# A change to a kernel

A Trainium2 kernel in Tile. Each change is traced through the code before it is run; then its result is given, and at the end why.

## The inputs

From the reference program:

~~~python
kernel_name = 'mk_conv_seq_d4_conv_nchw192_4d2840'
~~~

The reference program's inputs, by name, type and shape:

~~~text
x: float32 [4, 192, 64, 64]
L0_conv_gamma1: float32 [192]
L0_conv_beta1: float32 [192]
L0_conv_gamma2: float32 [192]
L0_conv_beta2: float32 [192]
L0_conv_temperature: float32 [6, 1, 1]
L0_conv_w_qkv: float32 [576, 192]
L0_conv_w_proj: float32 [192, 192]
L0_conv_w_p: float32 [18, 192, 3, 3]
L0_conv_b_p: float32 [18]
L0_conv_w_d: float32 [192, 192, 3, 3]
L0_conv_w_fc1: float32 [192, 768]
L0_conv_b_fc1: float32 [768]
L0_conv_w_fc2: float32 [768, 192]
L0_conv_b_fc2: float32 [192]
L1_conv_g_w: float32 [96, 192]
L1_conv_g_b: float32 [96]
L1_conv_theta_w: float32 [96, 192]
L1_conv_theta_b: float32 [96]
L1_conv_phi_w: float32 [96, 192]
L1_conv_phi_b: float32 [96]
L1_conv_W_w: float32 [192, 96]
L1_conv_W_b: float32 [192]
L2_conv_n1g: float32 [192]
L2_conv_n1b: float32 [192]
L2_conv_qkv_w: float32 [576, 192]
L2_conv_qkv_b: float32 [576]
L2_conv_temp: float32 [6, 1, 1]
L2_conv_rpb: float32 [225, 6]
L2_conv_proj_w: float32 [192, 192]
L2_conv_proj_b: float32 [192]
L2_conv_hft_w: float32 [192, 1, 3, 3]
L2_conv_hft_b: float32 [192]
L2_conv_n2g: float32 [192]
L2_conv_n2b: float32 [192]
L2_conv_fc1_w: float32 [768, 192]
L2_conv_fc1_b: float32 [768]
L2_conv_sgn_g: float32 [384]
L2_conv_sgn_b: float32 [384]
L2_conv_sg_w: float32 [384, 1, 3, 3]
L2_conv_sg_b: float32 [384]
L2_conv_fc2_w: float32 [192, 384]
L2_conv_fc2_b: float32 [192]
L3_conv_w1: float32 [48, 192]
L3_conv_gamma: float32 [48]
L3_conv_beta: float32 [48]
L3_conv_running_mean: float32 [48]
L3_conv_running_var: float32 [48]
L3_conv_w2: float32 [1728, 48]
L3_conv_b2: float32 [1728]
L3_conv_bias: float32 [192]
~~~

## The kernel

This version passes the check below. Parts that the changes do not touch are left out, as marked.

~~~python
from contextlib import ExitStack
import numpy as np
import concourse.bass as bass
import concourse.tile as tile
from concourse import mybir
from concourse.masks import make_identity
from concourse._compat import with_exitstack
F32 = mybir.dt.float32
I32 = mybir.dt.int32
AF = mybir.ActivationFunctionType
ALU = mybir.AluOpType
AX = mybir.AxisListType
PSUM = bass.MemoryType.PSUM
DRAM = bass.MemoryType.DRAM
# ... lines 15 to 22 stand in the diff
NT = 33
XNW = WP * WP + 4
MID = WP + 1
TROWS = 35 * 128
RING = 11
GATHER_STEPS = NT * 9 + 12
TAPS = [(0, 1), (2, 3), (4, 5), (6, 7), (8,)]
QN, G, EXTRA = 256, 4, 2
NQ, NG = HW // QN, HW // 128 // G
WS, STRIDE, PAD = 8, 6, 3
NWIN = 11
SW = STRIDE * NWIN + 2
WG = 4
_V96 = [
    ("l0_g1", 1), ("l0_b1", 1), ("l0_g2", 1), ("l0_b2", 1), ("l0_bfc2", 1), ("l0_temp", 1),
# ... lines 38 to 48 left out
def conv_seq_kernel(ctx: ExitStack, tc: tile.TileContext, a, out: bass.AP):
# ... lines 50 to 54 left out
    stats = ctx.enter_context(pool_of(name="stats", bufs=2))
    dram = ctx.enter_context(pool_of(name="tables", bufs=1, space=DRAM))
    def const(shape, name):
        return wpool.tile(shape, F32, tag=name, name=name)
    def load(name, shape, src):
        t = const(shape, name)
        nc.sync.dma_start(out=t, in_=src)
        return t
    n96 = sum(2 * n for _, n in _V96) + len(_V96_ONE)
    v96 = load("v96", [P, n96], a["v96"])
    V = {}
    at = 0
    for name, n in _V96:
        V[name] = v96[:, at : at + 2 * n].rearrange("p (k n) -> p k n", k=2)
        at += 2 * n
    for name in _V96_ONE:
        V[name] = v96[:, at : at + 1]
        at += 1
    def halves(name, pool=None):
        return halves_of(name, a[name].rearrange("(k p) n -> p k n", p=P), pool or wpool)
    def halves_of(name, src, pool):
        t = pool.tile(list(src.shape), F32, tag=name, name=name)
        nc.sync.dma_start(out=t, in_=src)
        return t
    def thick(name, m, pool):
        t = pool.tile([128, m, a[name].shape[1]], F32, tag=name, name=name)
        nc.sync.dma_start(out=t, in_=a[name].rearrange("(m p) n -> p m n", p=128))
        return t
    ident = const([128, 128], "ident")
# ... lines 84 to 89 stand in the diff
    nc.gpsimd.memset(ones, 1.0)
    spread = const([128, 4, 128], "spread")
    nc.gpsimd.memset(spread, 0.0)
    for j in range(4):
        nc.gpsimd.memset(spread[32 * j : 32 * j + 1, j, :], 1.0)
    eps = const([128, 1], "eps")
    nc.gpsimd.memset(eps, 1e-5)
    headmask = const([P, P], "headmask")
    nc.gpsimd.memset(headmask, NEG)
# ... lines 99 to 106 stand in the diff
        t = const(list(src.shape), name)
# ... lines 108 to 114 stand in the diff
        for name, m, n in _V128:
            V[name] = v128[:, at : at + m * n].rearrange("p (m n) -> p m n", m=m)
            at += m * n
        yield
        thetaT, phiT, gT = (late(n, a[n].rearrange("(k p) n -> p k n", p=P)) for n in ("thetaT", "phiT", "gT"))
        wW = late("wW", a["wW"])
        yield
        qkvT = const([P + 1, 2, 3 * C], "qkvT")
        in_turn(nc.sync.dma_start(out=qkvT[:P], in_=a["qkvT"].rearrange("(k p) n -> p k n", p=P)))
        in_turn(nc.sync.dma_start(out=qkvT[P : P + 1, 1, :], in_=a["qkvb"]))
        yield
        def folded(name, gamma, beta, bias_):
            n = a[name].shape[1]
            to = dram.tile([P, 2, n], F32, tag=f"scaled_{name}", name=f"scaled_{name}")
            b2 = const([128, n // 128], f"bias_{name}")
            with pool_of(name="fold", bufs=1) as fp, pool_of(name="foldps", bufs=1, space=PSUM) as pp:
                w = fp.tile([P, 2, n], F32, tag="w", name=f"w_{name}")
                in_turn(nc.sync.dma_start(out=w, in_=a[name].rearrange("(k p) n -> p k n", p=P)))
                p = pp.tile([128, n // 128], F32, tag="p", name=f"p_{name}")
                for m in range(n // 128):
                    for k in range(2):
                        nc.tensor.matmul(
                            p[:, m : m + 1], lhsT=w[:, k, bass.ts(m, 128)], rhs=beta[:, k], start=k == 0, stop=k == 1
                        )
                nc.vector.tensor_tensor(b2, p, bias_.rearrange("p m n -> p (m n)"), ALU.add)
                for k in range(2):
                    nc.vector.tensor_scalar_mul(w[:, k, :], w[:, k, :], gamma[:, k])
# ... lines 142 to 147 stand in the diff
        yield
        with pool_of(name="foldq", bufs=1, space=PSUM) as pp:
            p = pp.tile([128, 2, 512], F32, tag="p", name="p_qkv")
            n = 3 * C // 2
            for u in range(2):
                for k in range(2):
                    nc.tensor.matmul(
                        p[P : P + 1, u, 0:n], lhsT=V["l2_n1b"][:, k], rhs=qkvT[:P, k, bass.ts(u, n)], start=k == 0, stop=k == 1
                    )
            row = qkvT[P : P + 1, 1, :].rearrange("p (u n) -> p u n", u=2)
            nc.vector.tensor_tensor(row, row, p[P : P + 1, :, 0:n], ALU.add)
            for k in range(2):
                nc.vector.tensor_scalar_mul(qkvT[:P, k, :], qkvT[:P, k, :], V["l2_n1g"][:, k])
        yield
        outb = const([P, 2], "outb")
        with pool_of(name="outb", bufs=1, space=PSUM) as pp:
            p = pp.tile([P, 2], F32, tag="outb", name="pob")
            for h in range(2):
                nc.tensor.matmul(p[:, h : h + 1], lhsT=wW[:, bass.ts(h, P)], rhs=V["l1_gb"], start=True, stop=True)
            nc.vector.tensor_tensor(outb, p, V["l1_Wb"].rearrange("p k n -> p (k n)"), ALU.add)
        yield
        bias = const([128, 3, 2, WS * WS], "bias")
        N1 = 2 * WS - 1
        with pool_of(name="rpb", bufs=1) as rp:
            shifted = rp.tile([WS, HEADS, N1 * N1], F32, tag="shifted", name="shifted")
            n = N1 * N1 - WS + 1
            for iy in range(WS):
                in_turn(nc.sync.dma_start(
# ... lines 176 to 178 left out
            for e in range(HEADS):
                for ix in range(WS):
                    rows = shifted[:, e, :].rearrange("p (r c) -> p r c", c=N1)[:, WS - 1 - ix : 2 * WS - 1 - ix, 0:WS]
                    in_turn(nc.sync.dma_start(out=bias[WS * ix : WS * ix + WS, e % 3, e // 3, :], in_=rows))
                yield
        in_turn(nc.sync.dma_start(out=bias[64:128], in_=bias[0:64]))
        v48 = late("v48", a["v48"])
        yield
        headsel = const([128, 2, P], "headsel")
        nc.gpsimd.memset(headsel, 0.0)
        for h in range(2):
            for e in range(3):
                row = P + 2 * e + h
                in_turn(nc.sync.dma_start(out=headsel[row : row + 1, h, bass.ts(e, 32)], in_=ones[0:1, 0:32]))
        yield
        sel6 = const([128, 32], "sel6")
        for c in range(0, 32, HEADS):
            n = min(HEADS, 32 - c)
            in_turn(nc.sync.dma_start(out=sel6[P : P + HEADS, c : c + n], in_=ident[0:HEADS, 0:n]))
    def diagonals(name, w, m, taps, pool):
        p = w.shape[0]
        t = pool.tile([p, m, len(taps), p], F32, tag=f"diag_{name}", name=f"diag_{name}")
        for k in range(m):
            for j, tap in enumerate(taps):
# ... lines 203 to 205 left out
    with pool_of(name="zero", bufs=1) as zp:
        zero = zp.tile([128, 4 * C], F32, tag="zero", name="zero")
        nc.gpsimd.memset(zero, 0.0)
        for i in range(2):
            t = dram.tile([TROWS, 4 * C], F32, tag=f"table{i}", name=f"table{i}")
            first, last = 2 * WP + 2, WP + 1 + NT * 128
            nc.sync.dma_start(out=t[0:128], in_=zero)
            nc.sync.dma_start(out=t[128:first], in_=zero[: first - 128])
# ... lines 214 to 221 stand in the diff
            for j in range(4):
                nc.tensor.matmul(
                    pv[32 * j : 32 * j + 32, :], lhsT=mean[:, 0:32], rhs=sq[:, k, bass.ts(j, n // 4)],
                    start=k == 0, stop=k == m - 1,
                )
    def spread_quarters(r, n, p, ps, name):
        pb = ps.tile([128, 512], F32, tag="n", name=f"pb_{name}")[:p, :n]
        for j in range(4):
            nc.tensor.matmul(pb[:, bass.ts(j, n // 4)], lhsT=spread[:, j, :p], rhs=r, start=True, stop=True)
        return pb
    MEAN, DIFFERENCE, SQUARE, VARIANCE, INVERSE = range(5)
    def layer_norm_steps(src, n, dst, sb, ps, name, affine=None, rows=None, tag="v", bufs=2, own=""):
        pm = ps.tile([128, 512], F32, tag="n", name=f"pm_{name}")[:P, :n]
        for k in range(2):
            nc.tensor.matmul(pm, lhsT=mean192, rhs=src[:, k, :], start=k == 0, stop=k == 1)
        yield MEAN
        d = sb.tile([P, 2, 512], F32, tag=f"ln_d{own}", name=f"d_{name}", bufs=bufs)[:, :, :n]
        dst = d if dst is None else dst
        nc.vector.tensor_tensor(d, src, pm.unsqueeze(1).to_broadcast([P, 2, n]), ALU.subtract)
        yield DIFFERENCE
        sq = sb.tile([P, 2, 512], F32, tag=f"ln_sq{own}", name=f"sq_{name}")[:, :, :n]
        nc.scalar.activation(sq, d, AF.Square)
        yield SQUARE
        pv = ps.tile([128, 512], F32, tag=tag, name=f"pv_{name}", bufs=1)[:, 0 : n // 4]
        variances(pv, sq, mean192)
        r = sb.tile([128, 128], F32, tag="ln_r", name=f"r_{name}", bufs=2)[:, 0 : n // 4]
        nc.scalar.activation(r, pv, AF.Sqrt, bias=eps)
        yield VARIANCE
        nc.vector.reciprocal(r, r)
        yield INVERSE
        pb = spread_quarters(r, n, P, ps, name)
        for k in range(2):
            of, to, r = d[:, k, :], dst[:, k] if rows else dst[:, k, :], pb
            if rows:
                of, r = (t.rearrange("p (r c) -> p r c", r=rows) for t in (of, r))
            if affine is None:
                nc.vector.tensor_tensor(to, of, r, ALU.mult)
            else:
                nc.vector.tensor_tensor(of, of, r, ALU.mult)
                nc.scalar.activation(to, of, AF.Identity, bias=affine[1][:, k], scale=affine[0][:, k])
        return dst
# ... lines 263 to 270 left out
    def layer_norm(*args, **kw):
        return links(layer_norm_steps(*args, **kw))
    def given(b):
        return a["x"][b].rearrange("(k p) h w -> p k (h w)", p=P)
    def offsets(b, pool, kept=None, woven=False):
# ... lines 276 to 279 left out
        xn = big.tile([P, 2, XNW], F32, tag="x", name=f"xn_{b}")
        xnv = xn[:, :, 0 : WP * WP].rearrange("p k (r c) -> p k r c", r=WP)
        for k in range(2):
            nc.gpsimd.memset(xn[:, k, 0:MID], 0.0)
            nc.gpsimd.memset(xn[:, k, 65 * WP : XNW], 0.0)
            nc.gpsimd.memset(
                xn[:, k, 2 * WP - 1 : 65 * WP - 1].rearrange("p (r c) -> p r c", c=WP)[:, :, 0:2], 0.0
            )
            nc.gpsimd.memset(xnv[:, k, 64, 65:66], 0.0)
        with ExitStack() as s:
# ... lines 290 to 292 left out
            for i in range(NCH):
                xi = sb.tile([P, 2, CN], F32, tag="xi", name=f"xi_{b}_{i}", bufs=2)
                nc.sync.dma_start(out=xi, in_=given(b)[:, :, bass.ts(i, CN)])
                layer_norm(
                    xi, CN, xnv[:, :, 1 + 8 * i : 9 + 8 * i, 1:65], sb, ps, f"l0_{b}_{i}",
                    affine=(V["l0_g1"], V["l0_b1"]), rows=8,
# ... lines 299 to 312 left out
            def write_table():
                for g in range(NT // G):
# ... lines 315 to 318 left out
                    for j in range(G):
                        t0 = (g * G + j) * 128 + MID
                        pt = ps.tile([128, C], F32, tag="tr", name=f"pt_{b}_{g}_{j}")
                        for k in range(2):
                            nc.tensor.transpose(pt[:, bass.ts(k, P)], xn[:, k, t0 : t0 + 128], ident[:P, :P])
                        nc.scalar.copy(tt[:, j, :], pt)
                    for q in range(4):
                        e = g * G * 128 + (2 - q // 2) * WP + 2 - q % 2
# ... lines 327 to 331 left out
                nc.sync.dma_start(out=xn_drams[b % 2], in_=xn)
# ... lines 333 to 374 left out
    def gather(b, s, at, m2, kept=None):
# ... lines 376 to 378 left out
        sb = s.enter_context(pool_of(name="l0b", bufs=3))
        ps = s.enter_context(pool_of(name="l0bps", bufs=1, space=PSUM))
# ... lines 381 to 383 left out
        for taps in TAPS:
            if taps == TAPS[1]:
                wkT, wvT, wv, wprojT = (halves(n, keep) for n in ("wkT", "wvT", "wv", "wprojT"))
# ... lines 387 to 399 left out
            for t in range(NT):
# ... lines 401 to 412 left out
                for j, tap in enumerate(taps):
# ... lines 414 to 419 left out
                    row = sb.tile([128, 2, C], F32, tag="row", name=f"row_{b}_{t}_{tap}")
                    nc.scalar.activation(row, gt[:, :, 0, :], AF.Copy, scale=pos[:, t, 9 + tap : 10 + tap])
                    nc.vector.scalar_tensor_tensor(
                        row, gt[:, :, 1, :], fr[:, t, 9 + tap : 10 + tap], row, ALU.mult, ALU.add
                    )
                    nc.scalar.activation(xo[:, j, :], row[:, 0, :], AF.Copy, scale=pos[:, t, tap : tap + 1])
                    nc.vector.scalar_tensor_tensor(
                        xo[:, j, :], row[:, 1, :], fr[:, t, tap : tap + 1], xo[:, j, :], ALU.mult, ALU.add
# ... lines 428 to 430 left out
                for m in range(3):
                    nc.tensor.matmul(
                        acc[m // 2][:, bass.ts(m % 2, C)], lhsT=xo.rearrange("p j c -> p (j c)")[:, bass.ts(m, 128)],
                        rhs=tt, start=t == 0 and m % 2 == 0, stop=t == NT - 1, skip_group_check=True,
# ... lines 435 to 437 left out
            nc.scalar.copy(hs[:, m : m + 2, :], acc[0][:, 0 : 2 * C].rearrange("p (j c) -> p j c", c=C))
            nc.scalar.copy(hs[:, m + 2, :], acc[1][:, 0:C])
        att = keep.tile([P, 2, P], F32, name=f"att_{b}", tag="att")
        sb = s.enter_context(pool_of(name="l0c", bufs=1))
        pg = ps.tile([128, 512], F32, tag="h0", name=f"pg_{b}")[:P, 0 : 2 * C].rearrange("p (k o) -> p k o", k=2)
        for c in range(2):
            for m in range(14):
                rows = slice(0, 128 if m < 13 else 64)
                nc.tensor.matmul(
                    pg[:, c, :], lhsT=hs[rows, m, bass.ts(c, P)], rhs=wd[rows, m, :], start=m == 0 and c == 0,
                    stop=m == 13, skip_group_check=True,
                )
            yield
        ts = sb.tile([P, 2, C], F32, tag="ts", name=f"ts_{b}")
        nc.vector.tensor_copy(ts, pg)
        yield
        pa = ps.tile([128, 512], F32, tag="h1", name=f"pa_{b}")[:P, 0:C].rearrange("p (o d) -> p o d", o=2)
# ... lines 455 to 460 left out
        sq = hs[:P, 0:4, :].rearrange("p (k m) c -> p k m c", k=2)
        for c in range(2):
            pu = ps.tile([128, 512], F32, tag=f"h{c}", name=f"pu_{b}_{c}")[:P, 0 : 2 * C].rearrange("p (m c) -> p m c", m=2)
            for m, (w, split) in enumerate(((wkT, wk_long), (wvT, wv_long))):
# ... lines 465 to 467 left out
                nc.vector.tensor_tensor(sq[:, c, m, :], pu[:, m, :], w[:, c, :], ALU.mult)
            yield
        pn = ps.tile([128, 512], F32, tag="h0", name=f"pn_{b}")[:P, 0:C]
        pv = ps.tile([128, 512], F32, tag="h1", name=f"pv_{b}")[:P, 0:2]
        for c in range(2):
            nc.tensor.matmul(pn, lhsT=ones[:P, :P], rhs=sq[:, c, 0, :], start=c == 0, stop=c == 1)
        for h in range(2):
            for c in range(2):
                nc.tensor.matmul(
                    pv[:, h : h + 1], lhsT=sq[:, c, 1, bass.ts(h, P)], rhs=ones[:P, 0:1], start=c == 0, stop=c == 1
# ... lines 478 to 481 left out
        for r, p in ((rv, pv), (rk, pn)):
            nc.vector.tensor_scalar_max(r, p, 0.0)
            nc.scalar.activation(r, r, AF.Sqrt)
            nc.vector.tensor_scalar_max(r, r, 1e-12)
            nc.vector.reciprocal(r, r)
        yield
        nc.vector.tensor_tensor(att, att, rk.rearrange("p (k d) -> p k d", k=2), ALU.mult)
        mx = sb.tile([P, 2], F32, name=f"mx_{b}", tag="mx")
        den = sb.tile([P, 2], F32, name=f"den_{b}", tag="den")
        wc = hs[:P, 4:6, :]
        for h in range(2):
            nc.vector.scalar_tensor_tensor(
                att[:, h, :], att[:, h, :], V["l0_temp"][:, h], headmask, ALU.mult, ALU.add
            )
            nc.vector.tensor_reduce(mx[:, h : h + 1], att[:, h, :], AX.X, ALU.max, negate=True)
            nc.scalar.activation(
                att[:, h, :], att[:, h, :], AF.Exp, bias=mx[:, h : h + 1], accum_out=den[:, h : h + 1]
            )
        yield
        nc.vector.reciprocal(den, den)
        for h in range(2):
            nc.vector.tensor_scalar_mul(att[:, h, :], att[:, h, :], den[:, h : h + 1])
            pw = ps.tile([128, 512], F32, tag=f"h{h}", name=f"pw_{b}_{h}")[:P, 0:C]
# ... lines 505 to 541 stand in the diff
        load_normalized(0)
        attend(0)
        hn = norm(0)
        load(1)
        yield
        for i in range(NCH):
# ... lines 548 to 563 stand in the diff
            yield
            norm(i + 1, MEAN)
            widen(range(3, 6))
            norm(i + 1, SQUARE)
            yield
            norm(i + 1, VARIANCE)
            narrow(0)
            norm(i + 1, INVERSE)
# ... lines 572 to 578 stand in the diff
    def keys(b, ph, gx, sb, ps):
        nc.gpsimd.memset(gx[:, :, P : P + 1], 1.0)
        for i in range(NCH):
            cols = bass.ts(i, CN)
            x = sb.tile([P, 2, CN], F32, tag="x", name=f"xk_{b}_{i}")
            nc.sync.dma_start(out=x, in_=x_drams[b % 2][:, :, cols])
            p = ps.tile([128, CN], F32, tag="k", name=f"tp_{b}_{i}")[:P]
            for k in range(2):
                nc.tensor.matmul(p, lhsT=phiT[:, k, :], rhs=x[:, k, :], start=k == 0, stop=k == 1)
            nc.scalar.activation(ph[:, cols], p, AF.Identity, bias=V["l1_phib"])
            p = ps.tile([128, CN], F32, tag="k", name=f"g_{b}_{i}")[:, : 4 * P].rearrange("p (j c) -> p j c", j=4)
            for j in range(4):
                for k in range(2):
                    nc.tensor.matmul(
                        p[:, j, :], lhsT=x[:, k, bass.ts(j, 128)], rhs=gT[:, k, :], start=k == 0, stop=k == 1
# ... lines 594 to 596 left out
    def layer1(b, kv, beside):
        ph, gx = kv
        with ExitStack() as s:
# ... lines 600 to 614 left out
            xs, ths, tops = {}, {}, {}
            def slot(i, g):
                return slots[(i * NG + g) % len(slots)]
            def load(i):
                x = xs[i] = sb.tile([P, 2, QN], F32, tag="x", name=f"xc_{b}_{i}", bufs=4)
                nc.sync.dma_start(out=x, in_=x_drams[b % 2][:, :, bass.ts(i, QN)])
                p = ps1.tile([P, QN], F32, tag="a", name=f"th_{b}_{i}")
                for k in range(2):
                    nc.tensor.matmul(p, lhsT=thetaT[:, k, :], rhs=x[:, k, :], start=k == 0, stop=k == 1)
                ths[i] = sb.tile([P, QN], F32, tag="th", name=f"ths_{b}_{i}")
                nc.scalar.activation(ths[i], p, AF.Identity, bias=V["l1_thetab"])
            def score(i, g):
# ... lines 627 to 629 left out
                to = slot(i, g)
                nc.scalar.copy(to, p)
                if g == 1:
                    tops[i] = sb.tile([128, G, QN], F32, tag="top", name=f"top_{b}_{i}")
                    nc.vector.tensor_tensor(tops[i], slot(i, 0), to, ALU.max)
                elif g > 1:
                    nc.vector.tensor_tensor(tops[i], tops[i], to, ALU.max)
            def negated_max(i):
# ... lines 638 to 652 left out
                nc.scalar.copy(mb, pb.rearrange("p j n -> p (j n)"))
                return mb
            def finish(i, y):
                rd = sb.tile([P + 1, QN], F32, tag="rd", name=f"rd_{b}_{i}")
                nc.vector.reciprocal(rd[P : P + 1, :], y[P : P + 1, :])
                pd = ps1.tile([P, QN], F32, tag="a", name=f"pd_{b}_{i}")
                nc.tensor.matmul(pd, lhsT=ones[P : P + 1, :P], rhs=rd[P : P + 1, :], start=True, stop=True)
                nc.vector.tensor_tensor(y[:P], y[:P], pd, ALU.mult)
                x = xs.pop(i)
                for h in range(2):
                    p = ps1.tile([P, QN], F32, tag="a", name=f"wy_{b}_{i}_{h}")
                    nc.tensor.matmul(p, lhsT=wW[:, bass.ts(h, P)], rhs=y[:P], start=True, stop=True)
                    nc.vector.scalar_tensor_tensor(x[:, h, :], p, outb[:, h : h + 1], x[:, h, :], ALU.add, ALU.add)
                nc.sync.dma_start(out=x_drams[b % 2][:, :, bass.ts(i, QN)], in_=x)
# ... lines 667 to 677 left out
            for k in range(NQ * NG):
# ... lines 679 to 682 left out
                nc.vector.tensor_tensor(ex, ex, mbs[i].unsqueeze(1).to_broadcast([128, G, QN]), ALU.add)
# ... lines 684 to 700 left out
    def windows(b, oi, load_image):
        inside = slice(PAD, PAD + W)
        with ExitStack() as s:
# ... lines 704 to 708 left out
            for j in range(2):
                xs = s1.tile([P + 1, 2, WS, SW], F32, tag=f"xs{j}", name=f"xs{j}_{b}")
# ... lines 711 to 720 left out
            given, norms, xws, qws = {}, {}, {}, {}
# ... lines 722 to 725 left out
            def load(wr):
                r0, r1, at = new_rows(wr)
                t = given[wr] = sb.tile([P, 2, 512], F32, tag="xr", name=f"xr_{b}_{wr}")[:, :, 0 : (r1 - r0) * W]
                nc.sync.dma_start(out=t, in_=x_drams[b % 2][:, :, at * W : (at + r1 - r0) * W])
            def norm(wr, upto=None):
                r0, r1, _ = new_rows(wr)
                if wr not in norms:
                    norms[wr] = layer_norm_steps(
                        given.pop(wr), (r1 - r0) * W, sets[wr % 2][0][:P, :, r0:r1, inside], s1, ps, f"l2n1_{b}_{wr}",
                        rows=r1 - r0, tag="n", bufs=1,
                    )
                links(norms[wr], upto)
            def shared(wr, i):
                to, of = sets[wr % 2][i], sets[1 - wr % 2][i]
# ... lines 740 to 746 left out
            def project_rows(wr, h):
                xs, qs, ks = sets[wr % 2]
                r0, r1, _ = new_rows(wr)
                rows, n = slice(r0, r1), (r1 - r0) * W
# ... lines 751 to 774 left out
            def scores(wr, g):
                qw, ks = qws[wr], sets[wr % 2][2]
                p = ps.tile([128, 3, 512], F32, tag="s", name=f"s_{b}_{wr}_{g}")
                for w in range(WG):
                    of = min(WG * g + w, NWIN - 1)
                    for h in range(2):
                        for e in range(3):
                            rows = slice(32 * e, 32 * e + 32)
                            at = 128 * (w // 2) + 64 * h
# ... lines 784 to 802 left out
                sums = sb.tile([128, WG // 2, HEADS], F32, tag="sums", name=f"es_{b}_{wr}_{g}")
# ... lines 804 to 809 left out
            def turned(wr, g, pair, given):
# ... lines 811 to 813 left out
                pv = ps2.tile([128, 512], F32, tag="a", name=f"v_{b}_{wr}_{g}_{pair}")
# ... lines 815 to 829 left out
            def outputs(wr, pair, wins, v, et, sums):
                if wins[0] == 0:
                    pos[wr] = ps.tile([128, 2, WS, W], F32, tag="o", name=f"o_{b}_{wr}")
                for i, w in enumerate(wins):
# ... lines 834 to 836 left out
                    to = pos[wr][:, :, :, c0 + d0 : c0 + d1]
                    for e in range(3):
                        for h in range(2):
                            rows = slice(64 * h, 64 * h + 64)
# ... lines 841 to 845 left out
                    nc.tensor.matmul(
                        to[P : P + HEADS, 0], lhsT=sums[:, pair, :], rhs=pixels, start=first, stop=last,
                        skip_group_check=True,
                    )
            def collect(wr):
# ... lines 851 to 855 left out
                if wr > 0:
                    prev = ots.pop(wr - 1)
                    for of in ((slice(0, P + HEADS), 0), (slice(0, P), 1)):
                        to = ot[of + (slice(0, WS - STRIDE),)]
# ... lines 860 to 865 left out
            def inverses(wr):
                d0, d1, n, _ = ended(wr)
                q = n // 4
                of = ots[wr][P : P + HEADS, 0, d0:d1, :].rearrange("p r c -> p (r c)")
# ... lines 870 to 876 left out
            def finish(wr, h):
                d0, d1, n, at = ended(wr)
# ... lines 879 to 944 left out
        tiles = {}
# ... lines 946 to 960 left out
    def depthwise(strip, w, k, diag, taps, acc, ps, name):
        parts = strip.shape[0]
        def src(tap):
            return strip[:, k, tap // 3 : tap // 3 + 8, tap % 3 : tap % 3 + W]
        to = acc.rearrange("p (r c) -> p r c", c=W)
# ... lines 966 to 979 left out
    def project(b, x, oi, ps, taps, ahead):
        with ExitStack() as s:
# ... lines 982 to 987 left out
            def first(i):
# ... lines 989 to 1018 left out
                for k in range(2):
# ... lines 1020 to 1022 left out
                    for e in range(2):
                        to = t[:, k, 1 + e : 9 : 2, 1 : W + 1].rearrange("p r (c f) -> p r c f", f=2)
# ... lines 1025 to 1044 left out
    def mlp(b, x, sums, sb, ps, taps, hn):
        with ExitStack() as s:
# ... lines 1047 to 1050 left out
            z1s, z2s, norms, hns, ends = {}, {}, {}, {}, []
# ... lines 1052 to 1054 left out
            def widen(i, ms):
                if ms[0] == 3:
                    z1s[i] = s1.tile([128, 3, CN], F32, tag="z1", name=f"z1_{b}_{i}", bufs=3)
                    z2s[i] = s1.tile([128, 3, CN], F32, tag="z2", name=f"z2_{b}_{i}", bufs=2)
                for m in ms:
                    p = ps.tile([128, CN], F32, tag="h", name=f"h2_{b}_{i}_{m}")
                    for k in range(2):
                        nc.tensor.matmul(
                            p, lhsT=fc1b[:, k, bass.ts(m, 128)], rhs=hns[i][:, k, :], start=k == 0, stop=k == 1
                        )
                    nc.scalar.activation(
                        (z1s if m < 3 else z2s)[i][:, m % 3, :], p, AF.Gelu, bias=fc1b_bias[:, m : m + 1]
                    )
# ... lines 1068 to 1074 left out
            def gate_square(i):
                sq = sqs[i] = s1.tile([128, 3, CN], F32, tag="zsq", name=f"zsq_{b}_{i}")
                nc.scalar.activation(sq, z2s[i], AF.Square)
            def gate_variance(i):
                pv = ps.tile([128, 512], F32, tag="n", name=f"pvz_{b}_{i}")[:, 0:128]
# ... lines 1080 to 1082 left out
            def gate_scale(i):
# ... lines 1084 to 1087 left out
                for m in range(3):
                    nc.scalar.activation(
                        t[:, m, 1:9, 1 : W + 1], z2[:, m, :].rearrange("p (r c) -> p r c", c=W), AF.Identity,
                        bias=V["l2_sgnb"][:, m], scale=V["l2_sgng"][:, m],
# ... lines 1092 to 1098 left out
            def narrow(i):
                z1 = z1s.pop(i)
                for h in range(2):
                    p = ps.tile([128, CN], F32, tag="h", name=f"f2_{b}_{i}_{h}")[:P]
                    for m in range(3):
                        nc.tensor.matmul(p, lhsT=fc2b[:, m, bass.ts(h, P)], rhs=z1[:, m, :], start=m == 0, stop=m == 2)
                    ends.append((i, h, p))
            def end():
                while ends:
                    i, h, p = ends.pop(0)
                    to = x[:, h, bass.ts(i, CN)]
# ... lines 1110 to 1159 left out
    def layer3(b, x, sums, ps, alone):
        with ExitStack() as s:
# ... lines 1162 to 1167 left out
            nc.vector.tensor_reduce(mean, sums, AX.X, ALU.add)
            nc.vector.tensor_scalar_mul(mean, mean, 1.0 / HW)
            p = ps.tile([128, CN], F32, tag="h", name=f"pt_{b}")[:48, 0:1]
            for k in range(2):
                nc.tensor.matmul(p, lhsT=w1T[:, k, :], rhs=mean[:, k : k + 1], start=k == 0, stop=k == 1)
            gamma, beta, rmean, rvar = (v48[:, i : i + 1] for i in range(4))
            t = s1.tile([48, 2], F32, name=f"t_{b}", tag="t")
            nc.scalar.activation(t[:, 1:2], rvar, AF.Sqrt, bias=eps[:48])
            nc.vector.reciprocal(t[:, 1:2], t[:, 1:2])
            nc.vector.tensor_tensor(t[:, 0:1], p, rmean, ALU.subtract)
            nc.vector.tensor_scalar(t[:, 0:1], t[:, 0:1], gamma, t[:, 1:2], ALU.mult, ALU.mult)
            nc.vector.tensor_scalar(t[:, 0:1], t[:, 0:1], beta, 0.0, ALU.add, ALU.max)
            pw = ps.tile([128, CN], F32, tag="h", name=f"pw3_{b}")[:P, 0:8].rearrange("p (h t) -> p h t", h=2)
# ... lines 1181 to 1186 left out
            nc.vector.tensor_tensor(w, pw, V["l3_b2"][:, :, 0:4], ALU.add)
            xv = x.rearrange("p k (r c) -> p k r c", c=W)
# ... lines 1189 to 1197 left out
            for i in range(H // R):
                o = sb.tile([P, 2, R * W], F32, tag="o", name=f"out_{b}_{i}", bufs=3)
                ov = o.rearrange("p k (r c) -> p k r c", c=W)
                a0 = 1 if i == 0 else 0
                for k in range(2):
                    src = xv[:, k, R * i : R * i + R]
                    up = xv[:, k, R * i - 1 + a0 : R * i + R - 1]
                    if alone and (2 * i + k) % 5 in (2, 4):
                        p = ps.tile([128, CN], F32, tag="h", name=f"po3_{b}_{i}_{k}")[:P]
                        pv = p.rearrange("p (r c) -> p r c", c=W)
                        terms = [
                            (1, pv, up),
                            (0, pv[:, :, 1:W], up[:, :, 0 : W - 1]),
                            (2, pv[:, :, 0 : W - 1], up[:, :, 1:W]),
                            (3, pv[:, :, 1:W], src[:, :, 0 : W - 1]),
                        ]
                        for j, (tap, to, of) in enumerate(terms):
                            nc.tensor.matmul(
                                to, lhsT=diag[:, k, tap, :], rhs=of, start=j == 0, stop=j == 3, skip_group_check=True
                            )
                        nc.scalar.activation(o[:, k, :], p, AF.Identity, bias=V["l3_bias"][:, k])
                        continue
                    nc.scalar.activation(
                        ov[:, k, :, 1:W], src[:, :, 0 : W - 1], AF.Identity, bias=V["l3_bias"][:, k], scale=w[:, k, 3:4]
                    )
                    nc.gpsimd.tensor_copy(ov[:, k, :, 0:1], V["l3_bias"][:, k].unsqueeze(1).to_broadcast([P, R, 1]))
                    for tap, to, of in (
                        (1, ov[:, k, a0:, :], up),
                        (0, ov[:, k, a0:, 1:W], up[:, :, 0 : W - 1]),
                        (2, ov[:, k, a0:, 0 : W - 1], up[:, :, 1:W]),
                    ):
                        nc.vector.scalar_tensor_tensor(to, of, w[:, k, tap : tap + 1], to, ALU.mult, ALU.add)
                nc.sync.dma_start(out=dst[:, :, bass.ts(i, R * W)], in_=o)
                yield 0.5
    def rest(b, x, oi, sums, m2):
        with ExitStack() as s:
            alone = m2 is None
            sb = s.enter_context(pool_of(name="norms", bufs=1))
# ... lines 1236 to 1239 left out
            if not alone:
                other = mlp0(b + 1, m2, s.enter_context(pool_of(name="l0d", bufs=1)), sb, psums)
            credit = 0.0
            def main():
                hn = []
                def ahead():
                    hn.append(layer_norm(x[:, :, bass.ts(0, CN)], CN, None, sb, psums, f"l2n2_{b}_0"))
                yield from project(b, x, oi.pop(), psums, HFT_PE if alone else (), ahead)
                yield from mlp(b, x, sums, sb, psums, GATE_PE if alone else (), hn)
# ... lines 1249 to 1256 left out
    def weave(b, at, m2):
        def begin(s):
            parts = gather(b, s, at, m2)
            done = 0
            def go(step):
                nonlocal done
                upto = GATHER_STEPS + 1 if step is None else GATHER_STEPS * step // (NQ * NG)
                while done < upto:
                    done += 1
                    next(parts, None)
            return go
        return begin
    class Psums:
        def __init__(self, pools):
            self.pools = pools
        def tile(self, *args, tag, **kw):
            return self.pools[tag].tile(*args, tag=tag, **kw)
    begun, at_second = ExitStack(), None
# ... lines 1275 to 1281 stand in the diff
        for k, _ in enumerate(gather(0, s, at, m2, kept)):
            if k < 20 or not beside:
                continue
            if len(beside) == 2 and k % 4 == 0 or len(beside) == 1 and k % 13 == 0:
                try:
                    next(beside[0])
                except StopIteration as end:
                    at_second = end.value
                    beside.pop(0)
        assert not beside
    with ExitStack() as s:
        sb, pool = (s.enter_context(pool_of(name=n, bufs=1)) for n in ("norms0", "l0d0"))
        ps = s.enter_context(pool_of(name="l0dps", bufs=2, space=PSUM))
        wide = s.enter_context(pool_of(name="l0dps2", bufs=5, space=PSUM))
        for _ in mlp0(0, m2, pool, sb, Psums({"n": ps, "v": ps, "h": wide})):
            pass
    for b in range(B):
        with ExitStack() as s:
            sb = s.enter_context(pool_of(name="l1x", bufs=1))
            ph = sb.tile([P, HW], F32, name=f"ph_{b}", tag="ph")
# ... lines 1302 to 1308 stand in the diff
                    s2.enter_context(pool_of(name="l1kps", bufs=2, space=PSUM)),
                )
                if 0 < b < B - 1:
                    parts = offsets(b + 1, sb)
                    for _ in range(NCH):
                        next(parts)
                        next(making, None)
                    at = links(parts)
                for _ in making:
                    pass
            if b + 1 < B:
                beside = weave(b + 1, at, m2)
            layer1(b, (ph, gx), beside)
        begun.close()
        sums = stats.tile([P, 2, NCH], F32, tag="sums", name=f"sums_{b}")
        x = big.tile([P, 2, HW], F32, tag="x", name=f"x_{b}")
        def load_image():
            for q in range(NCH):
                nc.sync.dma_start(out=x[:, :, bass.ts(q, CN)], in_=x_drams[b % 2][:, :, bass.ts(q, CN)])
        oi = big.tile([P, 2, HW], F32, tag="x", name=f"oi_{b}")
# ... lines 1329 to 1331 left out
        rest(b, x, held, sums, m2)
# ... lines 1333 to 1336 left out
def _arrays(i):
    T = lambda v: np.ascontiguousarray(v.T)
    vec = {
        "l0_g1": i["L0_conv_gamma1"], "l0_b1": i["L0_conv_beta1"], "l0_g2": i["L0_conv_gamma2"],
        "l0_b2": i["L0_conv_beta2"], "l0_bfc2": i["L0_conv_b_fc2"],
# ... lines 1342 to 1352 left out
    v96 = [_halves(vec[n]) for n, _ in _V96] + [vec[n].reshape(P, 1) for n in _V96_ONE]
# ... lines 1354 to 1356 left out
    p0 = np.concatenate(
        [(p // WP + 1)[:, :, None] + tap // 3 - 1, (p % WP + 1)[:, :, None] + tap % 3 - 1], axis=2
    ).astype(np.float32)
    qkv = i["L0_conv_w_qkv"]
    return {
        "x": i["x"],
        "v96": np.concatenate(v96, axis=1),
# ... lines 1364 to 1368 left out
        "wkT": T(qkv[C : 2 * C]), "wvT": T(qkv[2 * C :]), "wv": qkv[2 * C :],
        "wprojT": T(i["L0_conv_w_proj"]), "fc1": i["L0_conv_w_fc1"], "fc2": i["L0_conv_w_fc2"],
        "thetaT": T(i["L1_conv_theta_w"]), "phiT": T(i["L1_conv_phi_w"]), "gT": T(i["L1_conv_g_w"]),
        "wW": T(i["L1_conv_W_w"]),
        "qkvT": T(i["L2_conv_qkv_w"]), "qkvb": i["L2_conv_qkv_b"].reshape(1, 3 * C),
# ... lines 1374 to 1376 left out
        "v48": np.stack(
# ... lines 1378 to 1380 left out
def kernel(**inputs):
# ... lines 1382 to 1390 left out
    out = nc.dram_tensor("out_0_dram", (B, C, H, W), F32, kind="ExternalOutput").ap()
# ... lines 1392 to 1395 left out
~~~

## The check

Each version is built for the chip and then run in the instruction-level simulator with its race detector on. The run must end, and the outputs must be finite and agree with the reference within bounds. A version can fail by a data race, a semaphore race, a deadlock, NaN or inf, wrong values, a read of memory that it has not written, or a refusal by the build. The simulator fills memory that was never written with NaN and refuses most reads of bytes that still belong to an earlier tile. Tile gives a tile its slot at its first write; tiles of one tag take their slots in the order in which the code first writes them, while other ready work may be reordered; a deadlock over slots is found when the kernel is built.

## Change 1, to the kernel above

~~~diff
--- before.py
+++ after.py
@@ -15,8 +15,10 @@
 B, C, H, W = 4, 192, 64, 64
 HW = H * W
 P = 96
+M, Q = 128, 64
 NCH = 8
 CN = HW // NCH
+HN = CN // 2
 HEADS = 6
 NEG = -1.0e30
 WP = 66
@@ -84,6 +86,11 @@
     make_identity(nc, ident)
     mean192 = const([P, P], "mean192")
     nc.gpsimd.memset(mean192, 1.0 / C)
+    mean_all = const([M, 3, M], "mean_all")
+    nc.gpsimd.memset(mean_all[:, 0, :], 1.0 / C)
+    nc.gpsimd.memset(mean_all[:, 1:3, :], 0.0)
+    for q in range(2):
+        nc.gpsimd.memset(mean_all[Q * q : Q * q + Q, 1 + q, :], 1.0 / C)
     mean384 = const([128, 128], "mean384")
     nc.gpsimd.memset(mean384, 1.0 / (2 * C))
     ones = const([128, 128], "ones")
@@ -99,8 +106,8 @@
     for i in range(3):
         nc.gpsimd.memset(headmask[32 * i : 32 * i + 32, 32 * i : 32 * i + 32], 0.0)
     (
-        thetaT, phiT, gT, wW, qkvT, bias, v48, headsel, sel6, fc1_dram, fc1_bias, fc1b_dram, fc1b_bias, outb,
-    ) = (None for _ in range(14))
+        thetaT, phiT, gT, wW, qkvT, bias, v48, headsel, sel6, fc1_dram, fc1_bias, fc1b_dram, fc1b_bias, outb, bfc2,
+    ) = (None for _ in range(15))
     def in_turn(dma):
         tc.keep_in_program_order(dma)
     def late(name, src):
@@ -108,7 +115,7 @@
         in_turn(nc.sync.dma_start(out=t, in_=src))
         return t
     def constants():
-        nonlocal thetaT, phiT, gT, wW, qkvT, bias, v48, headsel, sel6, fc1_dram, fc1_bias, fc1b_dram, fc1b_bias, outb
+        nonlocal thetaT, phiT, gT, wW, qkvT, bias, v48, headsel, sel6, fc1_dram, fc1_bias, fc1b_dram, fc1b_bias, outb, bfc2
         n128 = sum(m * n for _, m, n in _V128)
         v128 = late("v128", a["v128"])
         at = 0
@@ -142,6 +149,11 @@
                 in_turn(nc.sync.dma_start(out=to, in_=w))
             return to, b2
         yield
+        bfc2 = const([M, 2], "bfc2")
+        at = 2 * sum(n for _, n in _V96[: [name for name, _ in _V96].index("l0_bfc2")])
+        for k, rows, to, of in ((0, P, 0, 0), (0, M - P, P, 1), (1, Q, 0, 1), (1, Q, Q, 1)):
+            c = M - P if k == 1 else 0
+            in_turn(nc.sync.dma_start(out=bfc2[to : to + rows, k : k + 1], in_=a["v96"][c : c + rows, at + of : at + of + 1]))
         fc1_dram, fc1_bias = folded("fc1", V["l0_g2"], V["l0_b2"], V["l0_bfc1"])
         yield
         fc1b_dram, fc1b_bias = folded("fc1T", V["l2_n2g"], V["l2_n2b"], V["l2_fc1b"])
@@ -214,8 +226,9 @@
             nc.sync.dma_start(out=t[last : last + 128], in_=zero)
             nc.sync.dma_start(out=t[last + 128 : TROWS], in_=zero[: TROWS - last - 128])
             tables.append(t)
-    xn_drams = [dram.tile([P, 2, XNW], F32, tag=f"xnd{i}", name=f"xnd{i}") for i in range(2)]
-    x_drams = [dram.tile([P, 2, HW], F32, tag=f"xd{i}", name=f"xd{i}") for i in range(2)]
+    xn_flat = [dram.tile([C, XNW], F32, tag=f"xnd{i}", name=f"xnd{i}") for i in range(2)]
+    x_flat = [dram.tile([C, HW], F32, tag=f"xd{i}", name=f"xd{i}") for i in range(2)]
+    xn_drams, x_drams = ([t.rearrange("(k p) n -> p k n", p=P) for t in ts] for ts in (xn_flat, x_flat))
     def variances(pv, sq, mean):
         m, n = sq.shape[1:]
         for k in range(m):
@@ -505,37 +518,104 @@
             nc.tensor.matmul(pw, lhsT=att[:, h, :], rhs=wprojT[:, h, :], start=True, stop=True)
             nc.vector.tensor_scalar_mul(wc[:, h, :], pw, rv[:, h : h + 1])
             yield
-        for k in range(2):
-            pm = ps.tile([128, 512], F32, tag=f"h{k}", name=f"pm2_{b}_{k}")[:P, 0:C]
+        pm = ps.tile([128, 512], F32, tag="h0", name=f"pm2_{b}_0")[:, 0:C]
+        for h in range(2):
+            nc.tensor.matmul(pm, lhsT=wv[:, h, 0:M], rhs=wc[:, h, :], start=h == 0, stop=h == 1)
+        nc.scalar.copy(m2[:, 0:C], pm)
+        nc.gpsimd.memset(m2[:, C:], 0.0)
+        yield
+        pm = ps.tile([128, 512], F32, tag="h1", name=f"pm2_{b}_1")[:, 0:C]
+        for q in range(2):
             for h in range(2):
                 nc.tensor.matmul(
-                    pm, lhsT=wv[:, h, bass.ts(k, P)], rhs=wc[:, h, :], start=h == 0, stop=h == 1
+                    pm[Q * q : Q * q + Q], lhsT=wv[:, h, M:C], rhs=wc[:, h, :], start=h == 0, stop=h == 1
                 )
-            nc.scalar.copy(m2[:, k, :], pm)
-            yield
+        for q in range(2):
+            rows = slice(Q * q, Q * q + Q)
+            nc.scalar.copy(m2[rows, C + M * q : C + M * q + M], pm[rows, 0:M])
+            nc.scalar.copy(m2[rows, C + 2 * M + Q * q : C + 2 * M + Q * q + Q], pm[rows, M:C])
+        yield
     def mlp0(b, m2, pool, sb, ps):
-        fc1, fc2 = halves_of("fc1", fc1_dram, pool), thick("fc2", 6, pool)
+        fc2 = thick("fc2", 6, pool)
+        fc1 = pool.tile([M, 2, 4 * C], F32, tag="fc1", name=f"fc1_{b}")
+        nc.sync.dma_start(out=fc1[0:P, 0, :], in_=fc1_dram[:, 0, :])
+        nc.sync.dma_start(out=fc1[P:M, 0, :], in_=fc1_dram[0 : M - P, 1, :])
+        for q in range(2):
+            nc.sync.dma_start(out=fc1[Q * q : Q * q + Q, 1, :], in_=fc1_dram[M - P :, 1, :])
         xs, xns, norms = {}, {}, {}
+        def parts(sb, at, dram, to):
+            yield sb[:, 0 : 2 * at], dram[0:M, to : to + 2 * at]
+            for q in range(2):
+                yield sb[Q * q : Q * q + Q, 2 * at :], dram[M:C, to + at * q : to + at * q + at]
         def load(i):
-            x = xs[i] = pool.tile([P, 2, CN], F32, tag="x", name=f"xa_{b}_{i}", bufs=2)
-            nc.sync.dma_start(out=x, in_=given(b)[:, :, bass.ts(i, CN)])
+            x = xs[i] = pool.tile([M, 3 * HN], F32, tag="x", name=f"xa_{b}_{i}", bufs=2)
+            for to, of in parts(x, HN, a["x"][b].rearrange("c h w -> c (h w)"), CN * i):
+                nc.sync.dma_start(out=to, in_=of)
         def load_normalized(i):
-            xn = xns[i] = pool.tile([P, 2, 8, WP], F32, tag="xn", name=f"xb_{b}_{i}")
-            r = (1 + 8 * i) * WP
-            nc.sync.dma_start(out=xn.rearrange("p k r c -> p k (r c)"), in_=xn_drams[b % 2][:, :, r : r + 8 * WP])
+            xn = xns[i] = pool.tile([M, 12, WP], F32, tag="xn", name=f"xb_{b}_{i}")
+            for to, of in parts(xn.rearrange("p r c -> p (r c)"), 4 * WP, xn_flat[b % 2], (1 + 8 * i) * WP):
+                nc.sync.dma_start(out=to, in_=of)
         def attend(i):
             x, xn = xs[i], xns.pop(i)
-            for h in range(2):
-                p = ps.tile([128, CN], F32, tag="h", name=f"o_{b}_{i}_{h}")[:P]
-                for k in range(2):
-                    nc.tensor.matmul(
-                        p.rearrange("p (r c) -> p r c", c=W), lhsT=m2[:, k, bass.ts(h, P)], rhs=xn[:, k, :, 1:65],
-                        start=k == 0, stop=k == 1,
-                    )
-                nc.vector.tensor_tensor(x[:, h, :], x[:, h, :], p, ALU.add)
+            p = ps.tile([128, CN], F32, tag="h", name=f"o_{b}_{i}_0")
+            nc.tensor.matmul(
+                p.rearrange("p (r c) -> p r c", c=W), lhsT=m2[:, 0:M], rhs=xn[:, 0:8, 1:65], start=True, stop=False,
+                skip_group_check=True,
+            )
+            for q in range(2):
+                nc.tensor.matmul(
+                    p[:, bass.ts(q, HN)].rearrange("p (r c) -> p r c", c=W), lhsT=m2[:, C + M * q : C + M * q + M],
+                    rhs=xn[:, 8:12, 1:65], start=False, stop=True, skip_group_check=True,
+                )
+            nc.vector.tensor_tensor(x[:, 0:CN], x[:, 0:CN], p, ALU.add)
+            p = ps.tile([128, CN], F32, tag="h", name=f"o_{b}_{i}_1")[:, 0:HN]
+            for q in range(2):
+                nc.tensor.matmul(
+                    p[Q * q : Q * q + Q].rearrange("p (r c) -> p r c", c=W), lhsT=m2[:, M:C], rhs=xn[:, 4 * q : 4 * q + 4, 1:65],
+                    start=True, stop=False, skip_group_check=True,
+                )
+            nc.tensor.matmul(
+                p.rearrange("p (r c) -> p r c", c=W), lhsT=m2[:, C + 2 * M :], rhs=xn[:, 8:12, 1:65], start=False, stop=True,
+                skip_group_check=True,
+            )
+            nc.vector.tensor_tensor(x[:, CN:], x[:, CN:], p, ALU.add)
             if i + 1 < NCH:
                 load_normalized(i + 1)
-            norms[i] = layer_norm_steps(x, CN, None, sb, ps, f"l0m_{b}_{i}", own="0")
+            norms[i] = norm_steps(x, i)
+        def over(d, of, p, op):
+            nc.vector.tensor_tensor(d[:, 0:CN], of[:, 0:CN], p, op)
+            for q in range(2):
+                rows = slice(Q * q, Q * q + Q)
+                nc.vector.tensor_tensor(d[rows, CN:], of[rows, CN:], p[rows, bass.ts(q, HN)], op)
+        def norm_steps(x, i):
+            pm = ps.tile([128, CN], F32, tag="n", name=f"pm_l0m_{b}_{i}")
+            nc.tensor.matmul(pm, lhsT=mean_all[:, 0, :], rhs=x[:, 0:CN], start=True, stop=False, skip_group_check=True)
+            for q in range(2):
+                nc.tensor.matmul(
+                    pm[:, bass.ts(q, HN)], lhsT=mean_all[:, 1 + q, :], rhs=x[:, CN:], start=False, stop=True,
+                    skip_group_check=True,
+                )
+            yield MEAN
+            d = sb.tile([M, 3 * HN], F32, tag="wide_d", name=f"d_l0m_{b}_{i}", bufs=2)
+            over(d, x, pm, ALU.subtract)
+            yield DIFFERENCE
+            sq = sb.tile([M, 3 * HN], F32, tag="wide_sq", name=f"sq_l0m_{b}_{i}")
+            nc.scalar.activation(sq, d, AF.Square)
+            yield SQUARE
+            pv = ps.tile([128, CN], F32, tag="v", name=f"pv_l0m_{b}_{i}", bufs=1)[:, 0:128]
+            for j in range(4):
+                to = pv[32 * j : 32 * j + 32, :]
+                nc.tensor.matmul(to, lhsT=mean_all[:, 0, 0:32], rhs=sq[:, bass.ts(j, 128)], start=True, stop=False)
+            for j in range(4):
+                to, at = pv[32 * j : 32 * j + 32, :], CN + 128 * (j % 2)
+                nc.tensor.matmul(to, lhsT=mean_all[:, 1 + j // 2, 0:32], rhs=sq[:, at : at + 128], start=False, stop=True)
+            r = sb.tile([128, 128], F32, tag="ln_r", name=f"r_l0m_{b}_{i}", bufs=2)
+            nc.scalar.activation(r, pv, AF.Sqrt, bias=eps)
+            yield VARIANCE
+            nc.vector.reciprocal(r, r)
+            yield INVERSE
+            over(d, d, spread_quarters(r, CN, M, ps, f"l0m_{b}_{i}"), ALU.mult)
+            return d
         def norm(i, upto=None):
             return links(norms[i], upto) if i < NCH else None
         load(0)
@@ -548,16 +628,32 @@
             x = xs.pop(i)
             gl = pool.tile([128, 6, CN], F32, tag="gl", name=f"gl_{b}_{i}")
             def widen(ms):
+                banks = {}
                 for m in ms:
-                    p = ps.tile([128, CN], F32, tag="h", name=f"h_{b}_{i}_{m}")
-                    for k in range(2):
-                        nc.tensor.matmul(p, lhsT=fc1[:, k, bass.ts(m, 128)], rhs=hn[:, k, :], start=k == 0, stop=k == 1)
-                    nc.scalar.activation(gl[:, m, :], p, AF.Gelu, bias=fc1_bias[:, m : m + 1])
-            def narrow(h):
-                p = ps.tile([128, CN], F32, tag="h", name=f"o2_{b}_{i}_{h}")[:P]
+                    banks[m] = ps.tile([128, CN], F32, tag="h", name=f"h_{b}_{i}_{m}")
+                    nc.tensor.matmul(
+                        banks[m], lhsT=fc1[:, 0, bass.ts(m, 128)], rhs=hn[:, 0:CN], start=True, stop=False, skip_group_check=True
+                    )
+                for m, q in zip((0, 1, 2, 0, 1, 2), (0, 1, 0, 1, 0, 1)):
+                    rows = slice(Q * q, Q * q + Q)
+                    nc.tensor.matmul(
+                        banks[ms[m]][:, bass.ts(q, HN)], lhsT=fc1[rows, 1, bass.ts(ms[m], 128)], rhs=hn[rows, CN:],
+                        start=False, stop=True, skip_group_check=True,
+                    )
+                for m in ms:
+                    nc.scalar.activation(gl[:, m, :], banks[m], AF.Gelu, bias=fc1_bias[:, m : m + 1])
+            def narrow(k):
+                p = ps.tile([128, CN], F32, tag="h", name=f"o2_{b}_{i}_{k}")[:, 0 : HN if k else CN]
                 for m in range(6):
-                    nc.tensor.matmul(p, lhsT=fc2[:, m, bass.ts(h, P)], rhs=gl[:, m, :], start=m == 0, stop=m == 5)
-                nc.vector.scalar_tensor_tensor(x[:, h, :], p, V["l0_bfc2"][:, h], x[:, h, :], ALU.add, ALU.add)
+                    if k == 0:
+                        nc.tensor.matmul(p, lhsT=fc2[:, m, 0:M], rhs=gl[:, m, :], start=m == 0, stop=m == 5)
+                        continue
+                    for q in range(2):
+                        nc.tensor.matmul(
+                            p[Q * q : Q * q + Q], lhsT=fc2[:, m, M:C], rhs=gl[:, m, bass.ts(q, HN)], start=m == 0, stop=m == 5
+                        )
+                to = x[:, CN:] if k else x[:, 0:CN]
+                nc.vector.scalar_tensor_tensor(to, p, bfc2[:, k : k + 1], to, ALU.add, ALU.add)
             if i + 1 < NCH:
                 attend(i + 1)
             widen(range(3))
@@ -572,7 +668,8 @@
             yield
             hn = norm(i + 1)
             narrow(1)
-            nc.sync.dma_start(out=x_drams[b % 2][:, :, bass.ts(i, CN)], in_=x)
+            for of, to in parts(x, HN, x_flat[b % 2], CN * i):
+                nc.sync.dma_start(out=to, in_=of)
             if i + 2 < NCH:
                 load(i + 2)
             yield
@@ -1275,7 +1372,7 @@
     second = begun.enter_context(pool_of(name="l0second", bufs=1))
     with ExitStack() as s:
         sb = s.enter_context(pool_of(name="l0first", bufs=1))
-        m2 = stats.tile([P, 2, C], F32, tag="m2", name="m2_0")
+        m2 = stats.tile([M, C + 3 * M], F32, tag="m2", name="m2_0")
         kept = sb.tile([128, NT, C], F32, tag="kept", name="kept")
         at = links(offsets(0, sb, kept))
         beside = [constants(), offsets(1, second, woven=True)]
@@ -1302,7 +1399,7 @@
             gx = sb.tile([128, HW // 128, P + 1], F32, name=f"gx_{b}", tag="gx")
             beside, m2, at = None, None, at_second
             if b + 1 < B:
-                m2 = stats.tile([P, 2, C], F32, tag="m2", name=f"m2_{b + 1}")
+                m2 = stats.tile([M, C + 3 * M], F32, tag="m2", name=f"m2_{b + 1}")
             with ExitStack() as s2:
                 making = keys(
                     b, ph, gx, s2.enter_context(pool_of(name="l1k", bufs=2)),
~~~

### Trace

1. Hunks in order.
- Constants M=128, Q=64, HN=256.
- New const `mean_all` [128,3,128], GpSimd memsets.
- `bfc2` joins the late names and the `nonlocal` list.
- `bfc2` [128,2] is filled by four DMAs from `a["v96"]`.
- DRAM `xnd`/`xd` become [192,n]; `xn_drams`, `x_drams` become views.
- End of `gather`: `m2` is built from PSUM tags h0, h1 and a GpSimd memset.
- `mlp0`: new `fc1`, `x` [128,768], `xn` [128,12,66], `attend`, `over`, `norm_steps` (tags wide_d, wide_sq, ln_r; PSUM n, v, h).
- `widen` holds three "h" tiles; `narrow` is split 128+64.
- `x` is stored through `parts`.
- `m2` becomes [128,576] in both places.

2. Layout. `parts(x,256,..,512i)`: columns 0:512 hold channels 0:128; columns 512:768 hold channels 128:192, rows 0:64 for pixels 0:256 and rows 64:128 for pixels 256:512. For `xn`, at=264: rows 0:8 take 528 elements, rows 8:12 take 264, offset 264q. At i=7, to=57·66=3762 ends at 4290, inside XNW=4360. The views "(k p) n -> p k n" keep channel 96k+p, so other users see the same bytes. The store reverses the load exactly.

3. `bfc2`. at=2·4=8, matching `V["l0_bfc2"]`. Column 0: rows 0:96 from half 0, rows 96:128 from half 1 rows 0:32 (channels 96:128). Column 1: c=32, rows 32:96 of half 1 (channels 128:192), twice. All 256 elements are written in `constants()`, and `assert not beside` precedes the first `mlp0`. `fc1` follows the same mapping from `fc1_dram`, all rows written.

4. `m2`. Columns 0:192: input channels 0:128 against all outputs. The h1 tile: groups q=0 (partitions 0:64) and q=1 (64:128) lie in different quadrants of one bank, which the Trainium skill page "PSUM — Partial Sum Buffer" calls independent. Copies: q=0 writes rows 0:64 at 192:320 and 448:512; q=1 writes rows 64:128 at 320:448 and 512:576. The rest is zero by `nc.gpsimd.memset(m2[:, C:], 0.0)`, on SBUF, ordered by Tile against the copies. Nothing unwritten remains.

5. `attend`, first tile. `start=True` writes 128×512 and sets every bit; each q adds `m2[:, 192+128q : ...]`, whose zero half removes the other pixel half. Second tile: two `start=True` matmuls on quadrants 0-1 and 2-3, `xn` rows 4q:4q+4, weights `m2[:, 128:192]`. The final matmul uses the block-diagonal `m2[:, 448:576]`, adding on all four quadrants where bits are set. All matmuls here have K=128, one row tile. Values agree with the old form.

6. `norm_steps`. Mean: slice 0 is 1/192 everywhere; slice 1+q is nonzero on rows 64q:64q+64 only, so each pixel half gets 128+64 channels. `over` reads `of[rows, CN:]` and `p[rows, ts(q,HN)]`: one PSUM input, one SBUF input, same start partition 0 or 64. Variance: quarter j, pixels 128j:128j+128. j=0: slice 1, at 512; j=1: slice 1, at 640; j=2: slice 2, at 512; j=3: slice 2, at 640. These match the layout of step 2. Four groups are open at once but each owns one quadrant, so no `start` clears another. `spread_quarters(r,512,128,..)` uses `spread[:, j, :128]`, in bounds.

7. `widen`, row tiles. The K=128 matmuls start banks 0,1,2. The zip gives (bank,q): (0,0),(1,1),(2,0),(0,1),(1,0),(2,1). All six pairs occur once, so the sums are complete. Can two row tiles write one bank together? q=0 reads partitions 0:64, q=1 reads 64:128; these are different row tiles, and both write all four quadrants of each bank. The PSUM page says different row tiles may not access one bank at the same time and software must synchronise them. The Trainium skill page "TensorE: Matmul & The Clock Gate" says matmuls start and end in program order, yet matmuls on distinct row groups overlap within a few ns.

8. Does order separate them? Label the six A0(b0,rows lo), A1(b1,hi), A2(b2,lo), A3(b0,hi), A4(b1,lo), A5(b2,hi). Neighbours always differ in bank. A2 shares A0's row tile and A3 follows A2; A3 shares A1's tile; A4 shares A2's. Each same-bank pair (A0,A3), (A1,A4), (A2,A5) thus has between its members a matmul on the earlier member's own row tile: A2, A3 excluded for the first, so A2 for (A0,A3); A3 for (A1,A4); A4 for (A2,A5). If a matmul on an occupied tile starts only once its predecessor has streamed, the later member cannot overlap the earlier one. The Trainium skill does not say that a same-tile successor guarantees completed PSUM writes, and no printed semaphore separates the pairs. The printed `scores` and `outputs` use row tiles too, but their output lines are left out. The suspicion narrows without closing: the guard is the interleaving alone.

9. PSUM slots. `widen` needs three "h" slots live before its first activation. The first `mlp0` has `wide` bufs=5. `attend(i+1)` takes two, released by VectorE adds that depend only on loads and `m2`. In `rest`, lines 1236 to 1239 with the `psums` pools are left out. There `mlp0` shares "h" with `mlp`, whose `narrow` leaves two tiles in `ends` until `end()`; whether a weave point falls between is in lines left out. With five slots 2+3 fits; the printed lines show no cycle.

10. SBUF per partition. Growth: `mean_all` 1536 B, `m2` 2×768 B, `bfc2` small. Shrink: `x` 2×1024 B, `xn` 1056 B; wide_d 2×3072 and wide_sq 3072 replace ln_d0 2×4096 and ln_sq0 4096, assuming pool bufs 1. The `mlp0` phases shrink; other phases grow about 3 KiB. The total cannot be formed from the printed lines.

11. `narrow`. k=0: six matmuls, full bank, bias column 0. k=1: q=0 and q=1 interleave with `start=m == 0` on separate quadrant pairs, so neither clears the other; these are column tiles on disjoint partitions, all K=128. Bias column 1 repeats channels 128:192 on both halves. `x` with bufs=2: `load(i + 2)` comes after the store of `x` i, which frees its slot.

12. Weighing. Layouts, written-bits and first writes all close by hand. No fault is certain on the printed lines. The riskiest new access is the pair of row-tile matmuls into one bank in `widen`; the line standing against it is `zip((0, 1, 2, 0, 1, 2), (0, 1, 0, 1, 0, 1))`, which keeps neighbours on different banks with a same-tile matmul between each pair. A bank conflict reported there ranks first among possible faults, a slot cycle on "h" or lack of space in unprinted pools after it. The forecast is a pass, with moderate confidence.

Verdict before the run: it passes the check (chance of passing: 60 in 100).

### Result

The version failed with a data race.

~~~text
PsumBankConflict: PSUM bank conflict (core 0): PE WRITE(h_0_0_0_4975) and the earlier PE WRITE(h_0_0_0_4975) both use PSUM bank 5, partitions 0-31, and nothing orders them: the earlier instruction is PE instruction #1381 and engine PE is only synchronized with PE instructions through #1376. PSUM collision: two Tensor Engine matmuls from different row tiles (stationary operands at SBUF partitions 0 and 64, tiling mode 64x128) write the same PSUM bank quadrant (partitions 0-127 and 0-127) without ordering. The PE array runs different row tiles of one tiling mode concurrently; on trn2 this is NRT error 1004 (PSUM_COLLISION) at 4 or more fp32 columns per matmul and silently wrong sums at 1-2 columns.
Prior Instruction I-4981 :  PE Matmult wait:S[DVE_49]>=724 out=[dt.float32@h_0_0_0_4975_set:[[512, 128], [1, 256]]] in=[dt.float32@d_l0m_0_0_4930_set+512:[[768, 64], [1, 256]], dt.float32@fc1_0_4899_set+768:[[1536, 64], [1, 128]]] start_tensor_calc=False stop_tensor_calc=True tile_size=(64, 128) tile_position=(0, 0) 
Current Instruction I-4984 :  PE Matmult out=[dt.float32@h_0_0_0_4975_set+256:[[512, 128], [1, 256]]] in=[dt.float32@d_l0m_0_0_4930_set+49664:[[768, 64], [1, 256]], dt.float32@fc1_0_4899_set+99072:[[1536, 64], [1, 128]]] start_tensor_calc=False stop_tensor_calc=True tile_size=(64, 128) tile_position=(64, 0)  update:S[PE_49]+=8
~~~

## Trying a fix

Steps 7 and 8 found this: I-4981 is A0 and I-4984 is A3, both in `h_0_0_0_4975`, PSUM bank 5, from row tiles (0, 0) and (64, 0); the interleaving orders nothing. The repair gives each row tile its own banks, sorted by pixel half, so both tiles stay in use.

~~~diff
--- before.py
+++ after.py
@@ -629,18 +629,26 @@
             gl = pool.tile([128, 6, CN], F32, tag="gl", name=f"gl_{b}_{i}")
             def widen(ms):
-                banks = {}
-                for m in ms:
-                    banks[m] = ps.tile([128, CN], F32, tag="h", name=f"h_{b}_{i}_{m}")
-                    nc.tensor.matmul(
-                        banks[m], lhsT=fc1[:, 0, bass.ts(m, 128)], rhs=hn[:, 0:CN], start=True, stop=False, skip_group_check=True
-                    )
-                for m, q in zip((0, 1, 2, 0, 1, 2), (0, 1, 0, 1, 0, 1)):
-                    rows = slice(Q * q, Q * q + Q)
-                    nc.tensor.matmul(
-                        banks[ms[m]][:, bass.ts(q, HN)], lhsT=fc1[rows, 1, bass.ts(ms[m], 128)], rhs=hn[rows, CN:],
-                        start=False, stop=True, skip_group_check=True,
-                    )
-                for m in ms:
-                    nc.scalar.activation(gl[:, m, :], banks[m], AF.Gelu, bias=fc1_bias[:, m : m + 1])
+                for pair in (ms[:2], ms[2:]):
+                    banks = [
+                        ps.tile([128, CN], F32, tag="h", name=f"h_{b}_{i}_{pair[0]}_{q}") for q in range(2)
+                    ]
+                    for j, m in enumerate(pair):
+                        for q in range(2):
+                            nc.tensor.matmul(
+                                banks[q][:, bass.ts(j, HN)], lhsT=fc1[:, 0, bass.ts(m, 128)], rhs=hn[:, bass.ts(q, HN)],
+                                start=j == 0, stop=False, skip_group_check=True,
+                            )
+                    for j, m in enumerate(pair):
+                        for q in range(2):
+                            rows = slice(Q * q, Q * q + Q)
+                            nc.tensor.matmul(
+                                banks[q][:, bass.ts(j, HN)], lhsT=fc1[rows, 1, bass.ts(m, 128)], rhs=hn[rows, CN:],
+                                start=False, stop=True, skip_group_check=True,
+                            )
+                    for j, m in enumerate(pair):
+                        for q in range(2):
+                            nc.scalar.activation(
+                                gl[:, m, bass.ts(q, HN)], banks[q][:, bass.ts(j, HN)], AF.Gelu, bias=fc1_bias[:, m : m + 1]
+                            )
             def narrow(k):
                 p = ps.tile([128, CN], F32, tag="h", name=f"o2_{b}_{i}_{k}")[:, 0 : HN if k else CN]
~~~

Between its first write and its release, a bank now meets the K=128 matmuls and one row tile only. The `j == 0` start clears its bits, `j == 1` overwrites the other half, and the remainders add on set bits. Two "h" tiles are live at a time instead of three, and SBUF is unchanged. The new risks are the unwritten half bank of a single `m`, which nothing reads, and a later fault that this stop hid, such as one in `narrow`. A pass is likely. Chance of passing: 84 in 100.

The patched version passed the check.

The run confirms that the race is gone and that no second fault lay behind it in the simulator; the patched version was not run on a chip. The patch cures the fault, because one bank no longer meets both row tiles between its first write and its release, and its lines ask for no wait between the row tiles. The try said that two "h" tiles are live at a time; the code needs only two at once, but with free slots the second pair may be written while the first is still being read. It gives up the full-width matmuls and activations: one `widen` call now has 12 matmuls and 6 activations against 9 and 3, and takes four "h" tiles against three.

## Why change 1 failed

The deciding rule comes from the message and agrees with the Trainium skill page "PSUM — Partial Sum Buffer": two row tiles of one tiling mode may not write one bank and quadrant together, and software must synchronise them. Two matmuls in between did not count as order. Before the change every matmul in `widen` read its operands from partition 0 over P = 96 partitions, so only one row tile wrote each bank.

That page measured error 1004 for such overlap at 4 or more columns. Whether two matmuls spaced as here overlap on a chip was not tested.

The trace in hindsight. Step 7 held the deciding rule and step 8 the pair; step 8 then softened the suspicion: "If a matmul on an occupied tile starts only once its predecessor has streamed, the later member cannot overlap the earlier one." That premise was unsupported, and the step itself conceded that "no printed semaphore separates the pairs". Program order of matmuls was treated as near-synchronisation, although step 7 had noted that row tiles overlap.

Step 12 named the `zip` line as the guard and forecast a pass on an open suspicion. Its statement that no fault is certain on the printed lines did not hold: both row tiles wrote `banks[ms[m]]` with no wait between them, which called for a forecast of a data race.

The counts in steps 2, 3 and 10 recount correctly. The lower-ranked slot cycle and lack of space did not occur: the failing version and the patched version both built.

To carry over. When a change splits a contraction into matmuls whose operands start at different SBUF partitions, list the row tiles that write each PSUM bank quadrant. Two different row tiles of one tiling mode on one bank quadrant need synchronisation between them, such as a wait or an explicit drain, or separate banks; interleaving other matmuls between them is not synchronisation.
